# Four stacked layers of masked and grouped cross-attention over four batches

A Trainium2 kernel in Tile, and a series of changes to it. Each change is traced through the code, then its result is given.

The kernel runs 104 steps; each step may hold one masked unit of two heads (layers 0, 2 and 3) and one grouped unit (layer 1), taken from two batch streams by `order()`. TensorE forms projections, logits, value products and row sums in four two-bank PSUM slices, which the Python class `Place` hands out from a FIFO list. ScalarE evacuates PSUM and takes exponentials, VectorE handles maxima and normalisation, GpSimd keeps the masked running sums, and the sync queue loads weights. Scores live in `st_all`, two rings of nine SBUF slots whose ninth slot serves as `mx`, `acc` or scratch. Tile orders every access to a tile by its reads and writes, and a tagged buffer is handed on once its last accessor is done.

## The inputs

The reference program's inputs, by name, type and shape:

~~~text
x: float32 [4, 512, 256]
ctx_2048: float32 [4, 1024, 512]
mask_S_fk1: float32 [512]
mask_S_fk0: float32 [512]
L0_xattn_Wq: float32 [256, 1024]
L0_xattn_Wk: float32 [512, 1024]
L0_xattn_Wv: float32 [512, 1024]
L0_xattn_Wo: float32 [1024, 256]
L0_xattn_bo: float32 [256]
L0_xattn_token_indices_A: int32 [2]
L0_xattn_token_indices_B: int32 [2]
L1_xattn_wq: float32 [256, 256]
L1_xattn_wk: float32 [512, 64]
L1_xattn_wv: float32 [512, 64]
L1_xattn_wo: float32 [256, 256]
L1_xattn_norm_w: float32 [256]
L2_xattn_Wq: float32 [256, 1024]
L2_xattn_Wk: float32 [512, 1024]
L2_xattn_Wv: float32 [512, 1024]
L2_xattn_Wo: float32 [1024, 256]
L2_xattn_bo: float32 [256]
L2_xattn_token_indices_A: int32 [2]
L2_xattn_token_indices_B: int32 [2]
L3_xattn_Wq: float32 [256, 1024]
L3_xattn_Wk: float32 [512, 1024]
L3_xattn_Wv: float32 [512, 1024]
L3_xattn_Wo: float32 [1024, 256]
L3_xattn_bo: float32 [256]
L3_xattn_token_indices_A: int32 [2]
L3_xattn_token_indices_B: int32 [2]
~~~

## The kernel

This version passes the check below.

~~~python
from contextlib import ExitStack
import concourse.bass as bass
import concourse.tile as tile
from concourse import mybir
from concourse.masks import make_identity
from concourse._compat import with_exitstack
FP = mybir.dt.float32
BF = mybir.dt.bfloat16
I32 = mybir.dt.int32
AF = mybir.ActivationFunctionType
ALU = mybir.AluOpType
AX = mybir.AxisListType
PSUM = bass.MemoryType.PSUM
P = 128
B, S, C = 4, 512, 256
T, CT = 1024, 512
NI = S // P
NT = T // P
KC = C // P
KT = CT // P
EPS = 1e-5
SUPPRESS = 20.0
class Group:
    def __init__(self, **kw):
        self.__dict__.update(kw)
        self.masked = self.l != 1
        self.rows = [slice(64 * j, 64 * (j + 1)) for j in range(2)]
        self.name = f"{self.l}_{self.b}_{self.u}"
def units(b):
    out = []
    for l in range(4):
        for u in range(8):
            out.append(
                Group(l=l, b=b, u=u, p=u, r=u // 2, h=u % 2, first=u == 0, last=u == 7)
            )
    return out
MASKED_TURNS = (
    "00000000111....1111100000000..0011111111000000000000"
    "00111111111111111100000000..001111111100000011111111"
)
GROUPED_TURNS = (
    "...........00000000....11111111....................."
    ".....00000000........11111111......................."
)
def order():
    streams = [units(0) + units(2), units(1) + units(3)]
    steps = []
    for turns in zip(MASKED_TURNS, GROUPED_TURNS):
        steps.append([None if s == "." else streams[int(s)].pop(0) for s in turns])
        assert all(g is None or g.masked == (n == 0) for n, g in enumerate(steps[-1]))
    assert not any(streams)
    return steps
@with_exitstack
def kernel_body(ctx: ExitStack, tc: tile.TileContext, a: dict, out: bass.AP):
    nc = tc.nc
    def pool(name, **kw):
        return ctx.enter_context(tc.tile_pool(name=name, bufs=1, **kw))
    sb = pool("sb")
    ps = pool("ps", space=PSUM)
    def t_(shape, tag, name, bufs=1, dtype=FP):
        return sb.tile(shape, dtype, tag=tag, name=name, bufs=bufs)
    ps_all = ps.tile([P, 4, 1024], FP, tag="ps", name="ps")
    places = [0, 1, 2, 3]
    class Place:
        def __init__(self):
            self.n = places.pop(0)
            self.ap = ps_all[:, self.n, :]
        def back(self):
            places.append(self.n)
    st_all = t_([P, 2, NT + 1, 2 * S], "st", "st")
    def st_slot(n):
        return st_all[:, n // (NT + 1), n % (NT + 1), :]
    ctx.enter_context(tc.manual_schedule())
    ident = t_([P, P], "ident", "ident")
    make_identity(nc, ident)
    ones = t_([P, P], "ones", "ones")
    nc.vector.memset(ones, 1.0)
    eps = t_([P, 1], "eps", "eps")
    nc.vector.memset(eps, EPS)
    sel = t_([P, 4, 32], "sel", "sel")
    nc.vector.tensor_copy(
        sel, ident.rearrange("p (g d) -> p g d", d=32)[:, :, 16:17].to_broadcast([P, 4, 32])
    )
    row16 = t_([P, 2], "row16", "row16")
    nc.vector.reduce_sum(
        row16[:, 0:1], ident.rearrange("p (g d) -> p g d", d=32)[:, :, 16], axis=AX.X
    )
    nc.vector.tensor_scalar(row16[:, 1:2], row16[:, 0:1], -1.0, None, ALU.mult)
    def one_row(j):
        t = ident[:, j : j + 1]
        return t
    part = t_([P, 5], "part", "part")
    for n in range(3):
        nc.vector.tensor_tensor(part[:, n : n + 1], one_row(n), one_row(3 + n), ALU.add)
        nc.vector.tensor_tensor(part[:, n : n + 1], part[:, n : n + 1], one_row(64 + n), ALU.add)
        nc.vector.tensor_tensor(part[:, n : n + 1], part[:, n : n + 1], one_row(67 + n), ALU.add)
    for n in range(2):
        nc.vector.reduce_sum(part[:, 3 + n : 4 + n], ident[:, 3 * n : 3 * n + 3], axis=AX.X)
        rest = t_([P, 1], "rest", f"rest{n}")
        nc.vector.reduce_sum(rest, ident[:, 64 + 3 * n : 64 + 3 * n + 3], axis=AX.X)
        nc.vector.tensor_tensor(part[:, 3 + n : 4 + n], part[:, 3 + n : 4 + n], rest, ALU.add)
    aug_q = t_([P, S], "aug_q", "aug_q", dtype=BF)
    aug_k = {}
    MASKED = (0, 2, 3)
    NX = 4 * len(MASKED)
    FAR = 4.0 * T
    rank = t_([P, NX], "rank", "rank")
    key_rows = {}
    def order_keys():
        tok_i = t_([P, NX], "tok_i", "tok_i", dtype=I32)
        for i, l in enumerate(MASKED):
            for j, n in enumerate("AB"):
                at = 4 * i + 2 * j
                (nc.sync, nc.scalar, nc.gpsimd)[i].dma_start(
                    out=tok_i[:, at : at + 2],
                    in_=a[f"L{l}_xattn_token_indices_{n}"].partition_broadcast(P),
                )
        def room(n, k=NX):
            return st_slot(17)[:, n * 256 : n * 256 + k]
        def square(n):
            return room(n, NX * NX).rearrange("p (j i) -> p j i", i=NX)
        def of_j(t):
            return t.rearrange("p (j o) -> p j o", o=1).to_broadcast([P, NX, NX])
        def of_i(t):
            return t.rearrange("p (o i) -> p o i", o=1).to_broadcast([P, NX, NX])
        tok, valid, first, far = (t_([P, NX], n, n) for n in ("tok", "valid", "first", "far"))
        pos, key = t_([P, NT], "pos", "pos"), t_([P, NT], "key", "key")
        col, some = t_([P, 1], "col", "col"), t_([P, 4], "some", "some")
        before = square(0)
        nc.gpsimd.iota(
            before, pattern=[[1, NX], [-1, NX]], base=0, channel_multiplier=0,
            allow_small_or_imprecise_dtypes=True,
        )
        nc.gpsimd.iota(
            pos, pattern=[[P, NT]], base=0, channel_multiplier=1, allow_small_or_imprecise_dtypes=True
        )
        nc.vector.tensor_copy(tok, tok_i)
        nc.vector.tensor_scalar(far, tok, 0.0, float(T), ALU.is_lt, ALU.mult)
        nc.vector.tensor_tensor(tok, tok, far, ALU.add)
        nc.vector.tensor_scalar(valid, tok, 0.0, None, ALU.is_ge)
        nc.vector.scalar_tensor_tensor(valid, tok, float(T), valid, ALU.is_lt, ALU.mult)
        same = square(1)
        nc.vector.tensor_tensor(same, of_j(tok), of_i(tok), ALU.is_equal)
        nc.vector.scalar_tensor_tensor(same, before, 0.5, same, ALU.is_gt, ALU.mult)
        nc.vector.tensor_reduce(first, same, AX.X, ALU.max)
        nc.vector.scalar_tensor_tensor(first, first, 0.5, valid, ALU.is_lt, ALU.mult)
        nc.vector.tensor_tensor(same, of_j(tok), of_i(tok), ALU.is_gt)
        nc.vector.tensor_tensor(same, same, of_i(first), ALU.mult)
        nc.vector.reduce_sum(rank, same, axis=AX.X)
        nc.vector.reduce_sum(some[:, 0:1], first, axis=AX.X)
        nc.vector.tensor_tensor(far, tok, rank, ALU.subtract)
        nc.vector.scalar_tensor_tensor(far, far, -FAR, first, ALU.add, ALU.mult)
        nc.vector.tensor_scalar(far, far, FAR, None, ALU.add)
        nc.vector.tensor_copy(col, pos[:, 0:1])
        nc.vector.tensor_scalar(pos, pos, some[:, 0:1], None, ALU.subtract)
        beyond = room(2, NT * NX).rearrange("p (t j) -> p t j", j=NX)
        nc.vector.tensor_tensor(
            beyond, pos.rearrange("p (t o) -> p t o", o=1).to_broadcast([P, NT, NX]),
            far.rearrange("p (o j) -> p o j", o=1).to_broadcast([P, NT, NX]), ALU.is_ge,
        )
        nc.vector.reduce_sum(key, beyond, axis=AX.X)
        nc.vector.tensor_tensor(key, key, pos, ALU.add)
        nc.vector.tensor_scalar(far, rank, col, None, ALU.is_equal)
        nc.vector.tensor_tensor(far, far, first, ALU.mult)
        nc.vector.tensor_tensor(far, far, tok, ALU.mult)
        nc.vector.reduce_sum(some[:, 1:2], far, axis=AX.X)
        nc.vector.tensor_scalar(some[:, 2:3], pos[:, 0:1], 0.0, None, ALU.is_ge)
        nc.vector.scalar_tensor_tensor(
            key[:, 0:1], key[:, 0:1], some[:, 2:3], some[:, 1:2], ALU.mult, ALU.add
        )
        for b in range(B):
            key_rows[b] = t_([P, NT], f"key_rows{b}", f"key_rows{b}", dtype=I32)
            nc.vector.tensor_scalar(key_rows[b], key, float(T * b), None, ALU.add)
        nc.vector.scalar_tensor_tensor(rank, rank, 1.0, valid, ALU.add, ALU.mult)
        nc.vector.tensor_scalar(rank, rank, 1.0, None, ALU.subtract)
    def load_masks():
        def st_tile(name, shape, _n=[8]):
            _n[0] += 1
            return st_slot(_n[0])[:, 0 : shape[1]]
        m = st_tile("mask", (P, S))
        nc.vector.memset(m, 0.0)
        for j in range(2):
            for n, name in enumerate(("mask_S_fk1", "mask_S_fk0")):
                nc.sync.dma_start(
                    out=m[64 * j + 3 * n : 64 * j + 3 * n + 3, :], in_=a[name].partition_broadcast(3)
                )
        nc.vector.tensor_scalar(m, m, 1.0, SUPPRESS, ALU.subtract, ALU.mult)
        total = st_tile("mask_total", (P, S))
        nc.vector.memset(total, 0.0)
        for n in range(3):
            low = st_tile(f"mask_bf{n}", (P, S)).bitcast(BF)[:, 0:S]
            nc.vector.tensor_copy(low, m)
            wide = st_tile(f"mask_wide{n}", (P, S))
            nc.vector.tensor_copy(wide, low)
            nc.vector.scalar_tensor_tensor(
                total, wide, part[:, n : n + 1], total, ALU.mult, ALU.add
            )
            if n < 2:
                nc.vector.tensor_tensor(m, m, wide, ALU.subtract)
        nc.vector.tensor_copy(aug_q, total)
    def make_keys():
        key = st_slot(15)[:, 0:P]
        nc.gpsimd.iota(
            key, pattern=[[1, P]], base=0, channel_multiplier=0, allow_small_or_imprecise_dtypes=True
        )
        for i, l in enumerate(MASKED):
            at = []
            for j in range(2):
                t = st_slot(15 + i // 2)[:, (1 + 2 * (i % 2) + j) * P : (2 + 2 * (i % 2) + j) * P]
                one, two = (rank[:, 4 * i + 2 * j + n : 4 * i + 2 * j + n + 1] for n in range(2))
                nc.vector.tensor_scalar(t, key, one, None, ALU.is_equal)
                nc.vector.scalar_tensor_tensor(t, key, two, t, ALU.is_equal, ALU.max)
                at.append(t)
            nc.vector.scalar_tensor_tensor(at[0], at[1], 0.5, at[0], ALU.is_lt, ALU.mult)
            nc.vector.tensor_scalar(at[0], at[0], part[:, 3:4], None, ALU.mult)
            aug_k[l] = t_([P, P], f"aug_k{l}", f"aug_k{l}", dtype=BF)
            nc.vector.scalar_tensor_tensor(
                aug_k[l], at[1], part[:, 4:5], at[0], ALU.mult, ALU.add
            )
    columns = {}
    def load_column(name):
        t = t_([P, KC], "col" + name, "col" + name)
        nc.sync.dma_start(out=t, in_=a[name].rearrange("(k p) -> p k", p=P))
        columns[name] = t
    xs, ctx_t = {}, {}
    def new_state(l, b):
        xs[l, b] = t_([P, KC, S], "x", f"x_{l}_{b}", bufs=5)
        return xs[l, b]
    def load_parts(b, first):
        at_slot = [-1]
        def raw_tile(name, shape):
            if not first:
                return t_(list(shape), "stage", name)
            at_slot[0] += 1
            return st_slot(at_slot[0]).rearrange("p (i c) -> p i c", i=shape[1])
        def part_x():
            raw = raw_tile(f"xraw{b}", (P, NI, C))
            nc.sync.dma_start(out=raw, in_=a["x"][b].rearrange("(i p) c -> p i c", p=P))
            def rest():
                x = new_state(0, b)
                w = Place()
                m = w.ap
                for kc in range(KC):
                    for i in range(NI):
                        nc.tensor.transpose(
                            m[:, kc * S + i * P : kc * S + (i + 1) * P],
                            raw[:, i, kc * P : (kc + 1) * P], ident,
                        )
                return lambda: (nc.scalar.copy(x, m.rearrange("p (k q) -> p k q", q=S)), w.back())
            return rest
        def part_ctx(n):
            if n == 0:
                ctx_t[b] = t_([P, KT, T], "ctx", f"ctx{b}", bufs=3)
            raw = raw_tile(f"craw_{b}_{n}", (P, 2, CT))
            for i in range(2):
                nc.gpsimd.indirect_dma_start(
                    out=raw[:, i, :], out_offset=None,
                    in_=a["ctx_2048"].rearrange("b t c -> (b t) c"),
                    in_offset=bass.IndirectOffsetOnAxis(
                        ap=key_rows[b][:, 2 * n + i : 2 * n + i + 1], axis=0
                    ),
                )
            def rest():
                w = Place()
                m = w.ap
                for k in range(KT):
                    for i in range(2):
                        nc.tensor.transpose(
                            m[:, (2 * k + i) * P : (2 * k + i + 1) * P],
                            raw[:, i, k * P : (k + 1) * P], ident,
                        )
                def evacuate():
                    nc.scalar.copy(
                        ctx_t[b][:, :, 2 * n * P : 2 * (n + 1) * P],
                        m.rearrange("p (k q) -> p k q", q=2 * P),
                    )
                    w.back()
                return evacuate
            return rest
        context = [lambda n=n: part_ctx(n) for n in range(4)]
        return [part_x] + context if first else context + [part_x]
    def w_tile(g, n, kk, bufs):
        return t_([P, kk, P], f"w{n}", f"w{n}_{g.name}", bufs=bufs)
    def load_k(g):
        if g.masked or g.first:
            g.wk = load_kv(g, "k")
    def load_kv(g, n):
        w = w_tile(g, n, KT, 2)
        if g.masked:
            nc.sync.dma_start(
                out=w,
                in_=a[f"L{g.l}_xattn_W{n}"][:, g.p * P : (g.p + 1) * P].rearrange("(k p) c -> p k c", p=P),
            )
        else:
            nc.gpsimd.memset(w, 0.0)
            for k in range(KT):
                nc.sync.dma_start(
                    out=w[:, k, :].rearrange("p (g d) -> p g d", d=32)[:, :, 0:16],
                    in_=a[f"L1_xattn_w{n}"][k * P : (k + 1) * P, :].rearrange("p (g d) -> p g d", d=16),
                )
        return w
    def load_qvo(g):
        if g.masked or g.first:
            g.wv = load_kv(g, "v")
        if g.masked:
            cols = slice(g.p * P, (g.p + 1) * P)
            g.wq = w_tile(g, "q", KC, 2)
            nc.sync.dma_start(
                out=g.wq, in_=a[f"L{g.l}_xattn_Wq"][:, cols].rearrange("(k p) c -> p k c", p=P)
            )
        elif g.h == 0:
            g.wq = w_tile(g, "q1", KC, 1)
            nc.gpsimd.memset(g.wq, 0.0)
            for k in range(KC):
                nc.sync.dma_start(
                    out=g.wq[:, k, :].rearrange("p (g d) -> p g d", d=32)[:, :, 0:16],
                    in_=a["L1_xattn_wq"][k * P : (k + 1) * P, :].rearrange(
                        "p (g r d) -> p g r d", r=4, d=16
                    )[:, :, g.r, :],
                )
    def load_o(g):
        if g.masked or g.h == 1:
            g.wo = t_([P, C], "wo", f"wo_{g.name}", bufs=4)
        if g.masked:
            nc.sync.dma_start(out=g.wo, in_=a[f"L{g.l}_xattn_Wo"][g.p * P : (g.p + 1) * P, :])
        elif g.h == 1:
            nc.gpsimd.memset(g.wo, 0.0)
            for i in range(4):
                at = 64 * i + 16 * g.r
                nc.sync.dma_start(out=g.wo[32 * i : 32 * i + 16, :], in_=a["L1_xattn_wo"][at : at + 16, :])
    gq = {}
    def k_half(g, n):
        if not g.masked:
            return k_grouped(g, n)
        if n == 0:
            g.kt = t_([P, T], "kt", f"kt_{g.name}", bufs=2)
        w = Place()
        m = w.ap[:, 0:512]
        for k in range(KT):
            nc.tensor.matmul(
                m, lhsT=g.wk[:, k, :], rhs=ctx_t[g.b][:, k, n * 512 : (n + 1) * 512],
                start=(k == 0), stop=(k == KT - 1),
            )
        return lambda: (nc.scalar.copy(g.kt[:, n * 512 : (n + 1) * 512], m), w.back())
    def k_grouped(g, h):
        if h == 0:
            g.kts = [t_([P, T // 2], f"kt1{i}", f"kt1{i}_{g.name}") for i in range(2)]
            g.kt = g.kts[0]
        w = Place()
        m = w.ap[:, 0:512]
        for k in range(KT):
            for odd in range(2):
                nc.tensor.matmul(
                    m[64 * odd : 64 * (odd + 1), :], lhsT=g.wk[:, k, 64 * h : 64 * (h + 1)],
                    rhs=ctx_t[g.b][:, k, :].rearrange("p (i e q) -> p e i q", e=2, q=P)[:, odd],
                    start=(k == 0), stop=(k == KT - 1),
                )
        return lambda: (
            nc.scalar.activation(g.kts[h], m, AF.Identity, bias=row16[:, 0:1]), w.back()
        )
    def v_half(g, n):
        v_begin(g, n)
        return v_end(g, n)
    def v_begin(g, n):
        if n == 0:
            g.v = t_([P, NT, P], "v" if g.masked else "v1", f"v_{g.name}", bufs=2 if g.masked else 1)
        g.v_place = Place()
        v_quarter(g, n, 0)
    def v_quarter(g, n, half):
        m = g.v_place.ap[:, 0:512]
        for t in range(2 * half, 2 * half + 2):
            for k in range(KT):
                nc.tensor.matmul(
                    m[:, t * P : (t + 1) * P],
                    lhsT=ctx_t[g.b][:, k, (4 * n + t) * P : (4 * n + t + 1) * P], rhs=g.wv[:, k, :],
                    start=(k == 0), stop=(k == KT - 1),
                )
    def v_end(g, n):
        v_quarter(g, n, 1)
        w = g.v_place
        m = w.ap[:, 0:512]
        def evacuate():
            nc.scalar.copy(g.v[:, 4 * n : 4 * n + 4, :], m.rearrange("p (t q) -> p t q", q=P))
            w.back()
            if not g.masked:
                v = g.v.rearrange("p t (g d) -> p t g d", d=32)
                nc.vector.memset(v[:, 4 * n : 4 * n + 4, :, 16:17], 1.0)
        return evacuate
    def project_q(g):
        if g.masked:
            g.qt = t_([P, S], "qt", f"qt_{g.name}", bufs=2)
        else:
            g.qts = [t_([P, S], f"qt1{i}", f"qt1{i}_{g.name}") for i in range(2)]
            g.qt = g.qts[0]
        x = xs[g.l, g.b] if g.masked else gq[g.b, "xn"]
        w = Place()
        m = w.ap[:, 0:S]
        for k in range(KC):
            nc.tensor.matmul(m, lhsT=g.wq[:, k, :], rhs=x[:, k, :], start=(k == 0), stop=(k == KC - 1))
        def evacuate():
            if g.masked:
                nc.scalar.mul(g.qt, m, 0.125)
            else:
                for h in range(2):
                    here, there = (slice(64 * i, 64 * (i + 1)) for i in (h, 1 - h))
                    nc.scalar.mul(g.qts[h][here, :], m[here, :], 0.25)
                    nc.scalar.dma_start(out=g.qts[h][there, :], in_=g.qts[h][here, :])
            w.back()
        return evacuate
    def reciprocal_rows(out_, in_, room):
        turned = room[:, 0:S]
        short = t_([P, S // 32, 1], "short", f"short{len(turns)}")
        turns.append(0)
        nc.vector.transpose(turned, in_)
        nc.vector.reciprocal(short, turned.rearrange("p (c r) -> p c r", r=32)[:, :, 0:1])
        nc.vector.transpose(
            out_.rearrange("p (c r) -> p c r", r=32), short.to_broadcast([P, S // 32, 32])
        )
    turns = []
    def norm_square(b):
        gq[b, "xn"] = t_([P, KC, S], "xn", f"xn{b}")
        nc.scalar.activation(gq[b, "xn"], xs[1, b], AF.Square)
    def rms_norm(b, room):
        x, xn, nw = xs[1, b], gq[b, "xn"], columns["L1_xattn_norm_w"]
        w = Place()
        m = w.ap[:, 0:S]
        for k in range(KC):
            nc.tensor.matmul(m, lhsT=ones, rhs=xn[:, k, :], start=(k == 0), stop=(k == KC - 1))
        def evacuate():
            inv = t_([P, S], "stage", f"inv{b}")
            nc.scalar.activation(inv, m, AF.Sqrt, bias=eps, scale=1.0 / C)
            w.back()
            reciprocal_rows(inv, inv, room)
            for k in range(KC):
                nc.vector.scalar_tensor_tensor(
                    xn[:, k, :], x[:, k, :], nw[:, k : k + 1], inv, ALU.mult, ALU.mult
                )
        return evacuate
    def maxima_pair(g, i):
        for odd, w in enumerate(logits_pair(g, i)):
            if i == 0 and odd == 0:
                nc.scalar.copy(g.mx, w.ap)
            else:
                nc.vector.tensor_tensor(g.mx, g.mx, w.ap, ALU.max)
            w.back()
    def logits_pair(g, i):
        ws = [Place(), Place()]
        for odd in range(2):
            for j in range(2):
                rows = slice(64 * odd + 32 * j, 64 * odd + 32 * (j + 1))
                nc.tensor.matmul(
                    ws[odd].ap[:, j * S : (j + 1) * S], lhsT=g.kt[rows, i * P : (i + 1) * P],
                    rhs=g.qt[rows, :], start=True, stop=True,
                )
        return ws
    def lower_queries(g):
        w = Place()
        m = w.ap[:, 0:S]
        for n in range(NI):
            for c in range(4):
                column = NI * (c % 2) + n
                nc.tensor.matmul(
                    m[32 * c : 32 * (c + 1), n * P : (n + 1) * P],
                    lhsT=g.mcol[:, column : column + 1].to_broadcast([P, 32]), rhs=ident,
                    start=True, stop=True,
                )
        nc.vector.scalar_tensor_tensor(g.qt, m, row16[:, 1:2], g.qt, ALU.mult, ALU.add)
        w.back()
    def exponentials_pair(g, i):
        for odd, w in enumerate(logits_pair(g, i)):
            nc.scalar.activation(g.st[2 * i + odd], w.ap, AF.Exp)
            w.back()
    def scores(g, within):
        g.st = [st_slot((NT + 1) * g.ring + t) for t in range(NT)]
        g.mx = st_slot((NT + 1) * g.ring + NT)
        for t in range(NT):
            w = Place()
            m = w.ap
            keys = slice(t * P, (t + 1) * P)
            for j in range(2):
                nc.tensor.matmul(
                    m[:, j * S : (j + 1) * S], lhsT=g.kt[g.rows[j], keys], rhs=g.qt[g.rows[j], :],
                    start=True, stop=t > 0,
                )
            if t == 0:
                for j in range(2):
                    nc.tensor.matmul(
                        m[:, j * S : (j + 1) * S], lhsT=aug_k[g.l][g.rows[j], keys],
                        rhs=aug_q[g.rows[j], :], start=False, stop=True,
                    )
            nc.scalar.copy(g.st[t], m)
            w.back()
            if t:
                nc.vector.tensor_tensor(g.mx, g.st[0] if t == 1 else g.mx, g.st[t], ALU.max)
            if t == 5:
                within()
    def place_out(g):
        g.place = Place()
        g.po, g.psum = g.place.ap[:, 0:S], g.place.ap[:, S : 2 * S]
    def attend(g, blocks=range(NT)):
        for t in blocks:
            for j in range(2):
                rows = g.rows[j]
                if not g.masked:
                    rows = slice(64 * g.h + 32 * j, 64 * g.h + 32 * (j + 1))
                at, first, last = rows, 0, NT - 1
                if not g.masked:
                    at = slice(64 * (t % 2) + 32 * j, 64 * (t % 2) + 32 * (j + 1))
                    first, last = t % 2, NT - 2 + t % 2
                nc.tensor.matmul(
                    g.po[at, :], lhsT=g.v[:, t, rows], rhs=g.st[t][:, j * S : (j + 1) * S],
                    start=(t == first), stop=(t == last),
                )
    def keep_even(g):
        if g.h == 0:
            gq[g.b, "o"] = t_([P, S], "o1", f"o1_{g.name}")
        nc.scalar.copy(gq[g.b, "o"][64 * g.h : 64 * (g.h + 1), :], g.po[0:64, :])
    def keep_odd(g):
        half = gq[g.b, "o"][64 * g.h : 64 * (g.h + 1), :]
        nc.vector.tensor_tensor(half, half, g.po[64:128, :], ALU.add)
        if g.h == 0:
            g.place.back()
    def sums(g):
        if g.masked:
            for j in range(2):
                nc.tensor.matmul(
                    g.psum[g.rows[j], :], lhsT=ones[:, 0:64], rhs=g.acc[:, j * S : (j + 1) * S],
                    start=True, stop=True,
                )
        else:
            nc.tensor.matmul(
                g.psum, lhsT=sel.rearrange("p g d -> p (g d)"), rhs=gq[g.b, "o"], start=True, stop=True
            )
    def max_rows(g):
        g.mcol = t_([P, 2 * NI], "mcol", f"mcol_{g.name}", bufs=3)
        quarter = t_([P, 32], "quarter", f"quarter_{g.name}")
        half = t_([64, 32], "half", f"half_{g.name}")
        nc.vector.tensor_reduce(
            quarter, g.mx.rearrange("p (b x) -> p b x", x=32), AX.X, ALU.max, apply_transpose=True
        )
        nc.vector.tensor_tensor(half, quarter[0:64, :], quarter[64:128, :], ALU.max)
        of = half.rearrange("x (c h) -> x h c", h=4)
        for h in range(4):
            nc.vector.tensor_tensor(
                g.mcol[32 * h : 32 * (h + 1), :], of[0:32, h, :], of[32:64, h, :], ALU.max
            )
    def max_everywhere(g):
        g.mb_place = Place()
        g.mb = g.mb_place.ap
        for n in range(2 * NI):
            nc.tensor.transpose(
                g.mb[:, n * P : (n + 1) * P], g.mcol[:, n : n + 1].to_broadcast([P, P]), ident
            )
    def exponentials(g, t):
        st = g.st[t]
        nc.vector.tensor_tensor(st, st, g.mb, ALU.subtract)
        if t == NT - 1:
            g.mb_place.back()
        nc.scalar.activation(st, st, AF.Exp)
        if t == 0:
            return
        g.acc = g.mx
        if t < g.now:
            running_sum(g, t)
    def attend_last(g):
        place_out(g)
        parts_of = [g.st[t] for t in range(g.now, NT)] + [g.acc]
        def add(n):
            for j in range(2):
                nc.tensor.matmul(
                    g.psum[g.rows[j], :], lhsT=ones[:, 0:64], rhs=parts_of[n][:, j * S : (j + 1) * S],
                    start=(n == 0), stop=(n == NT - g.now),
                )
        for t in range(NT):
            for j in range(2):
                nc.tensor.matmul(
                    g.po[g.rows[j], :], lhsT=g.v[:, t, g.rows[j]], rhs=g.st[t][:, j * S : (j + 1) * S],
                    start=(t == 0), stop=(t == NT - 1),
                )
            if t >= g.now:
                add(t - g.now)
        add(NT - g.now)
    def running_sum(g, t):
        nc.gpsimd.tensor_tensor(g.acc, g.st[0] if t == 1 else g.acc, g.st[t], ALU.add)
    def normalise(g, room):
        g.ot = t_([P, S], "ot", f"ot_{g.name}", bufs=2)
        reciprocal_rows(g.ot, g.psum, room)
        nc.vector.tensor_tensor(g.ot, g.po if g.masked else gq[g.b, "o"], g.ot, ALU.mult)
        g.place.back()
    def project_out(g):
        x, acc = xs[g.l, g.b], xs.get((g.l + 1, g.b))
        opens = acc is None
        if opens:
            acc = new_state(g.l + 1, g.b)
        w = Place()
        m = w.ap
        for k in range(KC):
            nc.tensor.matmul(
                m[:, k * S : (k + 1) * S], lhsT=g.wo[:, k * P : (k + 1) * P], rhs=g.ot,
                start=True, stop=True,
            )
        y = m.rearrange("p (k q) -> p k q", q=S)
        if opens and g.masked:
            bo = columns[f"L{g.l}_xattn_bo"]
            for k in range(KC):
                nc.vector.scalar_tensor_tensor(
                    acc[:, k, :], y[:, k, :], bo[:, k : k + 1], x[:, k, :], ALU.add, ALU.add
                )
        else:
            nc.vector.tensor_tensor(acc, y, x if opens else acc, ALU.add)
        w.back()
    def store(b):
        x = xs[4, b]
        o = t_([P, NI, C], "stage", f"out{b}")
        w = Place()
        m = w.ap
        for i in range(NI):
            for k in range(KC):
                nc.tensor.transpose(
                    m[:, i * C + k * P : i * C + (k + 1) * P], x[:, k, i * P : (i + 1) * P], ident
                )
        nc.scalar.copy(o, m.rearrange("p (i c) -> p i c", c=C))
        w.back()
        nc.sync.dma_start(out=out[b].rearrange("(i p) c -> p i c", p=P), in_=o)
    steps = order()
    masked = [g for g, _ in steps if g]
    step_of = {(g.l, g.b, g.u): n for n, both in enumerate(steps) for g in both if g}
    for n, g in enumerate(masked):
        g.n, g.ring = n, n % 2
    def at(n):
        return steps[n] if 0 <= n < len(steps) else (None, None)
    def masked_at(n):
        return masked[n] if n < len(masked) else None
    def head(g):
        return steps[step_of[1, g.b, 0]][1]
    def share(g):
        g.kt = head(g).kts[g.h]
        if g.h == 1:
            g.qt = steps[step_of[1, g.b, g.u - 1]][1].qts[1]
    parts = {}
    for b in range(B):
        first = next(g for g in masked if (g.b, g.l, g.u) == (b, 0, 0))
        for n, part_of in enumerate(load_parts(b, first.n == 0)):
            at_step = -1
            if first.n:
                before = masked[first.n - 2]
                at_step = step_of[before.l, before.b, before.u] - 5 + n
            parts.setdefault(at_step, []).append(part_of)
    def run(items):
        for _, w in items:
            done = w()
            if callable(done):
                done()
    order_keys()
    rests = [p() for p in parts[-1]]
    g0, g1 = masked[0:2]
    load_k(g0)
    load_qvo(g0)
    load_k(g1)
    load_masks()
    make_keys()
    rests[1:1] = [lambda: project_q(g0)]
    rests[4:4] = [lambda: k_half(g0, 0)]
    for w in rests + [lambda: k_half(g0, 1)]:
        w()()
    load_k(masked[2])
    load_qvo(g1)
    for l in (0, 2, 3):
        load_column(f"L{l}_xattn_bo")
    load_column("L1_xattn_norm_w")
    attended = None
    count = 0
    ready = []
    left = {b: 32 - 4 for b in range(B)}
    for n in range(len(steps) + 2):
        g, lam = at(n)
        follows, coming = at(n + 1)
        soon = at(n + 2)[1]
        g1, attended = attended, g
        ring = count % 2
        count += 1 if g else 0
        rests = [p() for p in parts.get(n, ())] if n >= 0 else []
        def load_weights():
            if g and masked_at(g.n + 3):
                load_k(masked_at(g.n + 3))
            if at(n + 3)[1] and at(n + 3)[1].first:
                load_k(at(n + 3)[1])
            if g and masked_at(g.n + 2):
                load_qvo(masked_at(g.n + 2))
            if soon:
                load_qvo(soon)
            for each in (g, lam):
                if each:
                    load_o(each)
        if n > 0:
            load_weights()
        fill = []
        if follows:
            fill.append((1.7, lambda: project_q(follows)))
        if coming and coming.h == 0:
            fill.append((1.7, lambda: project_q(coming)))
        late = []
        if lam:
            def attend_grouped():
                lam.v = head(lam).v
                place_out(lam)
                attend(lam)
                return lambda: keep_even(lam)
            fill.append((3.6, attend_grouped))
            late.append(lambda: keep_odd(lam))
        if n == 0:
            fill += [(3.4, lambda h=h: k_half(g1_, h)) for g1_ in masked[1:2] for h in range(2)]
        if g and masked_at(g.n + 2):
            fill += [(3.4, lambda h=h: k_half(masked[g.n + 2], h)) for h in range(2)]
        if soon and soon.first:
            fill += [(3.4, lambda h=h: k_half(soon, h)) for h in range(2)]
        fill += [(1.0, rest) for rest in rests]
        def values(of):
            return [
                (1.8, lambda h=h, part=part: part(of, h)) for h in range(2) for part in (v_begin, v_end)
            ]
        if g and masked_at(g.n + 1):
            fill += values(masked[g.n + 1])
        if coming and coming.first:
            fill += values(coming)
        if g:
            g.now = NT if masked_at(g.n + 1) else 4
            scores(g, lambda: lower_queries(lam) if lam else None)
        elif lam:
            lower_queries(lam)
        outs, ready = ready, []
        if lam:
            lam.st = [st_slot((NT + 1) * ((count - 1 + (0 if g else 1) + 1) % 2) + t) for t in range(NT)]
            if g1:
                place_out(g1)
                sums(g1)
                attend(g1, range(0, 2))
            for i in range(NT // 2):
                if g1 and i < 3:
                    attend(g1, range(2 + 2 * i, 4 + 2 * i))
                exponentials_pair(lam, i)
        elif g1 and g:
            place_out(g1)
            attend(g1)
            sums(g1)
        elif g1:
            attend_last(g1)
        if n == 0:
            run(values(g))
        if g:
            max_rows(g)
        if lam and g1:
            normalise(g1, g1.mx)
            ready.append(g1)
        for each in outs:
            project_out(each)
            left[each.b] -= 1
        events = []
        if g:
            max_everywhere(g)
            events = [(0.4 + 1.13 * t, lambda t=t: exponentials(g, t)) for t in range(NT)]
        def pass_events(us):
            while events and events[0][0] < us:
                events.pop(0)[1]()
        def behind_exponentials():
            pass_events(99.0)
            while late:
                late.pop(0)()
        if g1 and not lam:
            late.append(lambda: normalise(g1, g1.mx))
        pairs = []
        if coming:
            coming.mx = st_slot((NT + 1) * (count % 2) + NT)
            start = 9.5 if g else 3.5
            pairs = [(start + us, i) for i, us in enumerate((0.0, 1.0, 5.5, 8.5))]
        now = 0.0
        def pair(i):
            if i == 0:
                behind_exponentials()
                share(coming)
            maxima_pair(coming, i)
        for us, w in fill:
            while pairs and pairs[0][0] <= now:
                pair(pairs.pop(0)[1])
                now += 1.0
            done = w()
            now += us
            if callable(done):
                pass_events(now)
                done()
        while pairs:
            pair(pairs.pop(0)[1])
        behind_exponentials()
        if lam and lam.h == 1:
            sums(lam)
        if coming:
            max_rows(coming)
        if lam and lam.h == 1:
            normalise(lam, st_slot((NT + 1) * (count % 2) + NT))
            ready.append(lam)
        if g1 and g1 not in ready:
            ready.append(g1)
        if soon and soon.first:
            norm_square(soon.b)
            rms_norm(soon.b, st_slot((NT + 1) * (count % 2) + NT))()
        if n == 0:
            load_weights()
        for b in range(B):
            if left[b] == 0:
                left[b] = -1
                store(b)
def kernel(**inputs):
    import numpy as _np
    import concourse.bacc as _bacc
    import concourse.tile as _tile
    from concourse import mybir as _mybir
    from concourse.bass_utils import run_bass_kernel_spmd as _run
    nc = _bacc.Bacc("TRN2", target_bir_lowering=False, num_devices=1)
    arrays, args = {}, {}
    for name, value in inputs.items():
        v = _np.ascontiguousarray(value)
        arrays[f"in_{name}_dram"] = v
        args[name] = nc.dram_tensor(
            f"in_{name}_dram", v.shape, _mybir.dt.from_np(v.dtype), kind="ExternalInput"
        ).ap()
    out = nc.dram_tensor("out_0_dram", (B, S, C), _mybir.dt.float32, kind="ExternalOutput").ap()
    with _tile.TileContext(nc) as tc:
        kernel_body(tc, args, out)
    r = _run(nc, [arrays], core_ids=[0])
    return r.results[0]["out_0_dram"]
~~~

## The check

Each version is built for the chip and then run in the instruction-level simulator with its race detector on. The run must end, and the outputs must be finite and agree with the reference within bounds. A version can fail by a data race (a PSUM bank conflict among them), a semaphore race, a deadlock, NaN or inf, wrong values, a read of memory that it has not written, or a refusal by the build. The simulator fills memory that was never written with NaN and refuses most reads of bytes that still belong to an earlier tile. Tile gives a tile its slot at its first write; tiles of one tag take their slots in the order in which the code first writes them, while other ready work may be reordered; a deadlock over slots is found when the kernel is built.

## Change 1, to the kernel above

~~~diff
--- before.py
+++ after.py
@@ -309,7 +309,7 @@
                 out=g.wq, in_=a[f"L{g.l}_xattn_Wq"][:, cols].rearrange("(k p) c -> p k c", p=P)
             )
         elif g.h == 0:
-            g.wq = w_tile(g, "q1", KC, 1)
+            g.wq = w_tile(g, "q", KC, 2)
             nc.gpsimd.memset(g.wq, 0.0)
             for k in range(KC):
                 nc.sync.dma_start(
@@ -404,7 +404,7 @@
                 for h in range(2):
                     here, there = (slice(64 * i, 64 * (i + 1)) for i in (h, 1 - h))
                     nc.scalar.mul(g.qts[h][here, :], m[here, :], 0.25)
-                    nc.scalar.dma_start(out=g.qts[h][there, :], in_=g.qts[h][here, :])
+                    nc.sync.dma_start(out=g.qts[h][there, :], in_=g.qts[h][here, :])
             w.back()
         return evacuate
     def reciprocal_rows(out_, in_, room):
@@ -582,9 +582,9 @@
         add(NT - g.now)
     def running_sum(g, t):
         nc.gpsimd.tensor_tensor(g.acc, g.st[0] if t == 1 else g.acc, g.st[t], ALU.add)
-    def normalise(g, room):
+    def normalise(g):
         g.ot = t_([P, S], "ot", f"ot_{g.name}", bufs=2)
-        reciprocal_rows(g.ot, g.psum, room)
+        reciprocal_rows(g.ot, g.psum, g.mx)
         nc.vector.tensor_tensor(g.ot, g.po if g.masked else gq[g.b, "o"], g.ot, ALU.mult)
         g.place.back()
     def project_out(g):
@@ -750,7 +750,7 @@
         if g:
             max_rows(g)
         if lam and g1:
-            normalise(g1, g1.mx)
+            normalise(g1)
             ready.append(g1)
         for each in outs:
             project_out(each)
@@ -767,7 +767,7 @@
             while late:
                 late.pop(0)()
         if g1 and not lam:
-            late.append(lambda: normalise(g1, g1.mx))
+            late.append(lambda: normalise(g1))
         pairs = []
         if coming:
             coming.mx = st_slot((NT + 1) * (count % 2) + NT)
@@ -796,7 +796,7 @@
         if coming:
             max_rows(coming)
         if lam and lam.h == 1:
-            normalise(lam, st_slot((NT + 1) * (count % 2) + NT))
+            normalise(lam)
             ready.append(lam)
         if g1 and g1 not in ready:
             ready.append(g1)
~~~

The grouped wq tile moves to the masked groups' tag with two buffers, the copies between halves of `g.qts` move to the sync queue, and `normalise` always takes `g.mx` as scratch. Two things are to be checked: whether each grouped wq gets a slot without waiting on a `project_q` issued after its own, and whether `lam.mx` holds no live `g.acc` when `normalise(lam)` writes it.

`wq` of masked units (0, 1, 3) and (0, 1, 4) is written at steps 9 and 10, but `MASKED_TURNS` pauses over steps 11 to 14, so their `project_q` calls come at steps 14 and 15. Grouped (1, 0, 2) asks for a third slot at step 11: a fault. At step 16 `lam.mx` and `g.acc` are both slot 8: another fault. Step 10 stops the kernel before either.

There `load_weights` puts the `wv` load of (0, 1, 4) on `nc.sync`, ahead of the two copies of `project_q(coming)`; `tc.manual_schedule()` keeps that order. Both `wv` slots belong to (0, 1, 3) and (1, 0, 0), which this step's `values` read. The Trainium skill's DMA page puts a wait on the issuing sequencer, so the copy into rows 64 to 127 of `qts[0]` stands behind the load.

The odd logits of `pair(0)` read those rows. `v_begin` for half 1 of (0, 1, 3) takes their Place; `values(coming)` starts on that of `pair(2)`'s odd logits. Neither `wv` is released, so the load never issues.

Verdict: it deadlocks.

Result: the version deadlocked.

~~~text
DeadlockException: Deadlock detected!
Tile wv_0_1_4_2031 (needed by I-2032, InstDMACopy from kernel.py::290) is waiting for a slot of tag 'wv' of pool 'sb' (bufs=2); all of that tag's slots are held by wv_0_1_3_1831, wv_1_0_0_1835.
If the tiles on a line above must be live at the same time, raise bufs= for their tag or give some of them another tag.
  line 827, in kernel: with _tile.TileContext(nc) as tc:
~~~

## Change 2, to the kernel above

~~~diff
--- before.py
+++ after.py
@@ -582,9 +582,9 @@
         add(NT - g.now)
     def running_sum(g, t):
         nc.gpsimd.tensor_tensor(g.acc, g.st[0] if t == 1 else g.acc, g.st[t], ALU.add)
-    def normalise(g, room):
+    def normalise(g):
         g.ot = t_([P, S], "ot", f"ot_{g.name}", bufs=2)
-        reciprocal_rows(g.ot, g.psum, room)
+        reciprocal_rows(g.ot, g.psum, g.mx)
         nc.vector.tensor_tensor(g.ot, g.po if g.masked else gq[g.b, "o"], g.ot, ALU.mult)
         g.place.back()
     def project_out(g):
@@ -750,7 +750,7 @@
         if g:
             max_rows(g)
         if lam and g1:
-            normalise(g1, g1.mx)
+            normalise(g1)
             ready.append(g1)
         for each in outs:
             project_out(each)
@@ -767,7 +767,7 @@
             while late:
                 late.pop(0)()
         if g1 and not lam:
-            late.append(lambda: normalise(g1, g1.mx))
+            late.append(lambda: normalise(g1))
         pairs = []
         if coming:
             coming.mx = st_slot((NT + 1) * (count % 2) + NT)
@@ -796,7 +796,7 @@
         if coming:
             max_rows(coming)
         if lam and lam.h == 1:
-            normalise(lam, st_slot((NT + 1) * (count % 2) + NT))
+            normalise(lam)
             ready.append(lam)
         if g1 and g1 not in ready:
             ready.append(g1)
~~~

`normalise` loses its `room` argument and always uses `g.mx` as scratch for `reciprocal_rows`, which for a grouped `lam` replaces a slot computed from `count`. Two things are to be checked: whether `lam.mx` is a different slot from any `g.acc` that a later `sums` still reads, and whether `max_rows(coming)` has read `coming.mx` before `normalise(lam)` writes any slot they share.

`coming.mx = st_slot((NT + 1) * (count % 2) + NT)` fixes a grouped unit's slot one step early. For grouped (1, 0, 5) this happens at step 15, where `count` has reached 12: slot 8. At step 16 that unit is `lam`, and the masked `g` beside it is `masked[12]` with `g.ring` 0, so `g.mx` is also slot 8. `exponentials` sets `g.acc = g.mx` and gathers all eight blocks there. After `behind_exponentials()`, `normalise(lam)` writes `turned = room[:, 0:S]` into columns 0 to 511 of slot 8. `sums(g1)` reads `g.acc` only at step 17, so the first head's sums are gone.

For `max_rows(coming)`, `count` is 13 at step 16, so `coming.mx` is slot 17, apart from `lam.mx`. In a step without `g`, such as 12, the two coincide at slot 17, but `max_rows(coming)` is written before `normalise(lam)`, and Tile keeps that read ahead of the write. This place holds.

The overwrite is an ordered one, so no race arises: masked head 0 of (0, 1, 4) is divided by the wrong row sums.

Verdict: it gives wrong values.

Result: the version gave wrong values.

~~~text
output 0 (4, 512, 256): relative error 1.047e-01 (under 2e-2 is asked for); farthest at (1, 463, 81): -0.774430513381958 for 0.10409080982208252
~~~

## Change 3, to the kernel above

~~~diff
--- before.py
+++ after.py
@@ -309,7 +309,7 @@
                 out=g.wq, in_=a[f"L{g.l}_xattn_Wq"][:, cols].rearrange("(k p) c -> p k c", p=P)
             )
         elif g.h == 0:
-            g.wq = w_tile(g, "q1", KC, 1)
+            g.wq = w_tile(g, "q", KC, 2)
             nc.gpsimd.memset(g.wq, 0.0)
             for k in range(KC):
                 nc.sync.dma_start(
~~~

The grouped query weights leave their own single-buffer tag and share the two slots of the masked groups' wq tag. Two things are to be checked: whether a grouped wq loaded while masked units pause finds a slot not held by masked weights whose `project_q` comes later, and whether each masked wq keeps its slot until its own `project_q` has read it.

Step 9 writes the `wq` of masked (0, 1, 3) and then of grouped (1, 0, 0); step 10 writes that of (0, 1, 4); step 11 writes that of (1, 0, 2). `project_q` of (1, 0, 0) runs at step 10 and frees its slot for (0, 1, 4). `MASKED_TURNS` has no masked unit at steps 11 to 14, so `project_q(follows)` reads (0, 1, 3) at step 14 and (0, 1, 4) at step 15. The memset of `g.wq` for (1, 0, 2) therefore meets two slots, both held.

Those readers cannot come forward. `project_q` of (1, 0, 2) belongs to step 12 and fills the queries for step 13. There all four Places are free, and four `exponentials_pair` calls take two each, so every PSUM slice receives logits computed from those queries. Whatever Place `project_q` of (0, 1, 3) takes at step 14 must wait for them.

Each masked `wq` does keep its slot until its own projection has read it, and that closes the circle: memset, `project_q` of (1, 0, 2), step 13 logits, `project_q` of (0, 1, 3), slot, memset.

Verdict: it deadlocks.

Result: the version deadlocked.

~~~text
DeadlockException: Deadlock detected!
Tile wq_1_0_2_2263 (needed by I-2264, InstMemset from kernel.py::313) is waiting for a slot of tag 'wq' of pool 'sb' (bufs=2); all of that tag's slots are held by wq_0_1_3_1833, wq_0_1_4_2033.
If the tiles on a line above must be live at the same time, raise bufs= for their tag or give some of them another tag.
  line 827, in kernel: with _tile.TileContext(nc) as tc:
~~~

## Change 4, to the kernel above

~~~diff
--- before.py
+++ after.py
@@ -384,7 +384,10 @@
             w.back()
             if not g.masked:
                 v = g.v.rearrange("p t (g d) -> p t g d", d=32)
-                nc.vector.memset(v[:, 4 * n : 4 * n + 4, :, 16:17], 1.0)
+                nc.scalar.copy(
+                    v[:, 4 * n : 4 * n + 4, :, 16:17],
+                    ones[:, 0:16].rearrange("p (t g o) -> p t g o", t=4, o=1),
+                )
         return evacuate
     def project_q(g):
         if g.masked:
~~~

The ones written into column 16 of each 32-column group of the grouped `g.v` now come from a ScalarE copy of `ones` instead of a VectorE memset. Two things are to be checked: whether the rearranged `ones[:, 0:16]` matches the destination slice in shape and holds 1.0 throughout, and whether the copy lands after the evacuation of `m` and before `attend` reads `g.v`.

`v` views `g.v` as `[P, NT, 4, 32]`, so `v[:, 4 * n : 4 * n + 4, :, 16:17]` has shape `[P, 4, 4, 1]`, or 16 elements per partition. `ones[:, 0:16]` with `t=4, o=1` leaves `g` = 4 and gives the same `[P, 4, 4, 1]`. `nc.vector.memset(ones, 1.0)` fills the whole tile at the start; afterwards `rms_norm`, `sums`, `attend_last` and this copy only read it. Both sides are FP32 in SBUF, and the Trainium skill's ScalarE page lists a plain copy among that engine's operations. Shape and value hold.

In `evacuate`, `nc.scalar.copy(g.v[:, 4 * n : 4 * n + 4, :], ...)` is written first and the copy of ones second. They overlap in column 16 of each group, so Tile records a write after a write and the ones land last. `w.back()` between them concerns only PSUM; the second copy does not read `m`.

`values(coming)` runs in the step before the head unit becomes `lam`. `attend` reads `g.v` as `lhsT`, which makes TensorE wait for both ScalarE writes. Column 16 holds 1.0 when it is read.

Verdict: it passes the check.

Result: the version passed the check.

## Change 5, to the kernel above

~~~diff
--- before.py
+++ after.py
@@ -390,7 +390,7 @@
         if g.masked:
             g.qt = t_([P, S], "qt", f"qt_{g.name}", bufs=2)
         else:
-            g.qts = [t_([P, S], f"qt1{i}", f"qt1{i}_{g.name}") for i in range(2)]
+            g.qts = [t_([P, S], f"qt1{i}", f"qt1{i}_{g.name}", bufs=1 + i) for i in range(2)]
             g.qt = g.qts[0]
         x = xs[g.l, g.b] if g.masked else gq[g.b, "xn"]
         w = Place()
@@ -518,8 +518,7 @@
     def keep_odd(g):
         half = gq[g.b, "o"][64 * g.h : 64 * (g.h + 1), :]
         nc.vector.tensor_tensor(half, half, g.po[64:128, :], ALU.add)
-        if g.h == 0:
-            g.place.back()
+        g.place.back()
     def sums(g):
         if g.masked:
             for j in range(2):
@@ -528,6 +527,8 @@
                     start=True, stop=True,
                 )
         else:
+            g.place = Place()
+            g.psum = g.place.ap[:, 0:S]
             nc.tensor.matmul(
                 g.psum, lhsT=sel.rearrange("p g d -> p (g d)"), rhs=gq[g.b, "o"], start=True, stop=True
             )
@@ -668,6 +669,8 @@
     for l in (0, 2, 3):
         load_column(f"L{l}_xattn_bo")
     load_column("L1_xattn_norm_w")
+    def values(of):
+        return [(1.8, lambda h=h, part=part: part(of, h)) for h in range(2) for part in (v_begin, v_end)]
     attended = None
     count = 0
     ready = []
~~~

The second grouped query tile gets two buffers, `keep_odd` always returns its Place, grouped `sums` takes a fresh one, and an outer `values` is added. Two things are to be checked: whether every Place is returned exactly once, with `g.po` no longer read after `keep_odd` and one free for `sums`, and whether SBUF has room for the extra `qt11` buffer.

For a grouped `lam`, `place_out` takes one Place, `keep_even` and `keep_odd` read `g.po`, and `keep_odd` returns it. With `h` 0 nothing more is taken. With `h` 1, `sums` takes a second Place and `normalise` returns that one, since `g.place` now names it. `normalise` reads `gq[g.b, "o"]` and the new `g.psum`, not `g.po`. Later writers of the old slice wait for its two reads under Tile's tracking. Before `sums(lam)`, `behind_exponentials()` has returned `mb_place`, `g1`'s Place is back, and every fill item has returned its own, so four are free. The new `g.psum` is 512 FP32, one bank.

`bufs=1 + i` keeps one `qt10` and gives `qt11` a second buffer of 2,048 bytes. With each tile padded to 32 bytes, the starting tiles total 210,464 bytes per partition, and the sum is now 212,512. The Trainium skill's SBUF page leaves 224 − 16, or about 208 KiB, so it fits.

The outer `values` is rebound by the loop's own definition before any call, so it issues nothing.

Verdict: it passes the check.

Result: the version passed the check.
